# A change to a kernel

A Trainium2 kernel in raw Bass. Each change is traced through the code before it is run; then its result is given, and at the end why.

## The inputs

From the reference program:

~~~python
kernel_name = 'mk_adaln_ffn_d2_seqx_r4_6b55d6'
~~~

The reference program's inputs, by name, type and shape:

~~~text
x: float32 [16, 256, 512]
cond_2048: float32 [16, 512]
L0_cond_rms_weight: float32 [512]
L0_cond_Wk: float32 [512, 512]
L0_cond_Wo: float32 [512, 512]
L0_cond_ln_gamma: float32 [512]
L0_cond_ln_beta: float32 [512]
L0_ffn_w1: float32 [2048, 512]
L0_ffn_w2: float32 [2048, 512]
L0_ffn_w3: float32 [512, 2048]
L1_ffn_Wr: float32 [512, 8]
L1_ffn_We: float32 [8, 512, 512]
L1_ffn_be: float32 [8, 512]
~~~

## The kernel

This version passes the check below. Parts that the changes do not touch are left out, as marked.

~~~python
from contextlib import ExitStack
import concourse.bass as bass
from concourse import mybir
F32 = mybir.dt.float32
F32R = mybir.dt.float32r
# ... lines 6 to 11 stand in the diff
P = 128
QD = 32
NQ = P // QD
QMAX = 127.0
CLIP = 1e-5
RMS_EPS = 1e-6
def adaln_ffn_moe(nc, x, cond, taps, rms_w, WkT, WoT, gamma, beta, w1T, w2T, w3T, Wr, We, be, out):
    B, S, D = x.shape
    FF = w1T.shape[1]
    E = We.shape[0]
    K = taps.shape[1]
    TOK = B * S
    NT = TOK // P
    TB = S // P
    BLK = 8
    NBLK = B * BLK
    KD = D // P
    KF = FF // P
    CH = 512
    NC = FF // CH
    NI = D // NQ
    GI = 16
    NG = NI // GI
# ... lines 35 to 40 stand in the diff
        def sem(name):
            return ctx.enter_context(nc.semaphore(name))
        def dram(name, shape):
            return nc.dram_tensor(name, shape, F32, kind="Internal").ap()
        proj_d = dram("proj_scratch", (B, D))
# ... lines 46 to 51 stand in the diff
            n = 4 if dt in (F32, F32R) else 2
            size = n
            for s in shape[1:]:
                size *= s
            assert at >= 0 and at + size // 4 <= words, (name, at, size, words)
            return nc.alloc_sbuf_tensor_at(name, list(shape), dt, offset=base + 4 * at)
        a_x, a_w12, a_w3, a_T = 0, NT * D, NT * D + KD * FF, NT * D + KD * FF + KF * D // 2
        a_h = a_T + NI * WIN
        X = place("X", a_x, [P, NT, D])
        XP = place("XP", a_x, [P, NBLK, NI])
        W12 = place("W12", a_w12, [P, KD, 2 * FF], BF16)
# ... lines 63 to 73 left out
        a_s = a_h + 4 * FF
# ... lines 75 to 93 left out
        IDF = place("IDF", a, [P, P])
        IDB = place("IDB", a + P, [P, P], BF16)
        sm = place("sm", a + P + P // 2, [P, 96])
        R = place("R", a_w3, [P, D])
# ... lines 98 to 107 left out
        AMX = place("AMX", a_w3 + 7 * D + 3 * P + B, [P, B])
        ATT = place("ATT", a_w3 + 7 * D + 3 * P + 2 * B, [P, KD * B])
        DOT, KSS, KRS, SCO, ATC = (sm[:, 64 + i:65 + i] for i in range(5))
        GMX, GSM = sm[0:1, 70:70 + B], EROW[:, 2 * P:2 * P + B]
# ... lines 112 to 114 left out
        HMS, HR, HM, HO, HI, HQ, OD, RSTD = (col(8 + i) for i in range(8))
        MV = [sm[:, 32 + 2 * t:34 + 2 * t] for t in range(2)]
        BS = [sm[:, 36 + 6 * t:42 + 6 * t] for t in range(2)]
        WSUM, WMEAN, WSC = ([sm[:, 48 + 3 * i + w:49 + 3 * i + w] for w in range(3)] for i in range(3))
# ... lines 119 to 151 stand in the diff
        TR = [bank[4].bitcast(BF16), bank[5].bitcast(BF16)]
        DN = bank[6]
        TY = bank[7].bitcast(BF16)
        x_in = [sem(f"x_in{i}") for i in range(8)]
        att_in, wo_in, norm_in, taps_in, taps_out = sem("att_in"), sem("wo_in"), sem("norm_in"), sem("taps_in"), sem("taps_out")
        w_in = [[sem(f"w_in{w}_{c}") for c in range(4)] for w in range(3)]
        T_in, proj_out = sem("T_in"), sem("proj_out")
        pj_in = [sem(f"pj_in{t}") for t in range(2)]
        x1_out = [sem(f"x1_out{t}") for t in range(2)]
        xp_in, z_out = sem("xp_in"), sem("z_out")
        const = sem("const")
        repr_sum, repr_ev, repr_T, repr_Tev, keys_done = sem("repr_sum"), sem("repr_ev"), sem("repr_T"), sem("repr_Tev"), sem("keys_done")
        rwq_done, kss_done, dot_done, krs_done = sem("rwq_done"), sem("kss_done"), sem("dot_done"), sem("krs_done")
        sco_done, row_done, soft_v, soft_e, colT_done = sem("sco_done"), sem("row_done"), sem("soft_v"), sem("soft_e"), sem("colT_done")
        att_v, att_pe, att_copy, proj_pe, proj_ev = sem("att_v"), sem("att_pe"), sem("att_copy"), sem("proj_pe"), sem("proj_ev")
        att_pool = sem("att_pool")
        w_abs, w_tot, w_step, w_round, w_tern = (sem(n) for n in ("w_abs", "w_tot", "w_step", "w_round", "w_tern"))
        sum_done, stats_done, mv_done, gam_done, y_done, ymax_done = (sem(n) for n in ("sum_done", "stats_done", "mv_done", "gam_done", "y_done", "ymax_done"))
        ysq_done, rstd_done, yo_done, yi_done, yq_done = (sem(n) for n in ("ysq_done", "rstd_done", "yo_done", "yi_done", "yq_done"))
        yint_done, yqt_done, tr1_done, qyt_done = (sem(n) for n in ("yint_done", "yqt_done", "tr1_done", "qyt_done"))
        pool_a = sem("pool_a")
        g_done, u_done, silu_done, hm_done = (sem(n) for n in ("g_done", "u_done", "silu_done", "hm_done"))
        hsq_done, hmax_done, ho_done, hi_done, hq_done = (sem(n) for n in ("hsq_done", "hmax_done", "ho_done", "hi_done", "hq_done"))
        pool_h = sem("pool_h")
        hint_done, qh_done, tr2_done, qt_done, down_done, x1_done = (sem(n) for n in ("hint_done", "qh_done", "tr2_done", "qt_done", "down_done", "x1_done"))
# ... lines 177 to 189 stand in the diff
                slot(n, n % TB, n == 0, False)
            with eng.Fori(2, B - 1) as b:
                for t in range(TB):
                    slot(b * TB + t, t, False, False)
            for t in range(TB):
# ... lines 195 to 201 stand in the diff
            sp.dma_start(QB[:], bass.AP(cond.tensor, D, [[0, P], [1, D]])).then_inc(att_in, 16)
            for i in range(8):
                w = NT // 8
                sp.dma_start(X[:, w * i:w * i + w, :], x.rearrange("b (u p) d -> p (b u) d", p=P)[:, w * i:w * i + w, :]) \
                    .then_inc(x_in[i], 16)
            sp.dma_start(GAM[:], bass.AP(gamma.tensor, 0, [[0, P], [1, D]])).then_inc(norm_in, 16)
            sp.dma_start(BET[:], bass.AP(beta.tensor, 0, [[0, P], [1, D]])).then_inc(norm_in, 16)
            sp.wait_ge(const, 8)
            sp.dma_start(TZ[:, :, WIN - K:WIN], taps.rearrange("(k p) u -> p k u", p=P)).then_inc(taps_in, 16)
# ... lines 211 to 218 left out
            sp.dma_start(proj_d, PROJ[0:B, :]).then_inc(proj_out, 16)
            sp.wait_ge(proj_out, 16)
            def load_pj(n, t):
# ... lines 222 to 224 left out
                sp.dma_start(PJ[t][:], bass.AP(proj_d.tensor, b * D, [[0, P], [1, D]])).then_inc(pj_in[t], 16)
            def store_x1(n, t):
                sp.wait_ge(x1_done, n + 1)
                sp.dma_start(x1_d[bass.ds(n * P, P), :], X1[t][:]).then_inc(x1_out[t], 16)
            def load_xp(b):
                for t in range(TB):
                    sp.wait_ge(x1_out[t], 16 * b + 16)
                for j in range(NQ):
                    src = bass.AP(x1_d.tensor, b * S * D + j * NI, [[D, QD], [QD * D, BLK], [1, NI]])
                    sp.dma_start(XP[QD * j:QD * j + QD, bass.ds(b * BLK, BLK), :], src).then_inc(xp_in, 16)
# ... lines 235 to 238 left out
            for j in range(NQ):
                src = bass.AP(taps_d.tensor, j * NI * PADW, [[1, QD], [PADW, NI], [1, WIN]])
                sp.dma_start(T[QD * j:QD * j + QD, :, :], src).then_inc(T_in, 16)
# ... lines 242 to 245 left out
            with sp.Fori(1, B - 1) as b:
# ... lines 247 to 250 left out
                store_x1(b * TB, 0)
            store_x1(NT - 3, 1)
            load_xp(B - 2)
            store_x1(NT - 2, 0)
# ... lines 255 to 295 stand in the diff
            pool.memset(SELW[:], 1.0).then_inc(const, 1)
            pool.memset(MHALF, -0.5).then_inc(const, 1)
            pool.memset(TZ[:], 0.0).then_inc(const, 1)
            pool.wait_ge(const, 4)
            pool.affine_select(out=IDF[:], in_=ONES[:], compare_op=ALU.is_equal, fill=0.0, base=0,
                               pattern=[[-1, P]], channel_multiplier=1).then_inc(const, 1)
            pool.affine_select(out=SELW[:], in_=SELW[:], compare_op=ALU.is_ge, fill=0.0, base=QD * (P - NQ),
                               pattern=[[-QD, 2 * P - NQ]], channel_multiplier=1).then_inc(const, 1)
            pool.affine_select(out=MSK[:], in_=ONES[:, 0:B], compare_op=ALU.is_ge, fill=0.0, base=0,
                               pattern=[[-BLK, B]], channel_multiplier=1).then_inc(const, 1)
            pool.wait_ge(const, 7)
            pool.affine_select(out=SELW[:], in_=SELW[:], compare_op=ALU.is_ge, fill=0.0, base=QD - 1 - QD * (P - NQ),
                               pattern=[[QD, 2 * P - NQ]], channel_multiplier=-1)
            pool.affine_select(out=MSK[:], in_=MSK[:], compare_op=ALU.is_ge, fill=0.0, base=BLK - 1,
                               pattern=[[BLK, B]], channel_multiplier=-1)
            pool.tensor_copy(IDB[:], IDF[:]).then_inc(const, 1)
            pool.wait_ge(kss_done, 1)
            pool.tensor_scalar(KRS, KSS, 1.0 / D, RMS_EPS, ALU.mult, ALU.add).then_inc(att_pool, 1)
            pool.wait_ge(att_pool, 1)
            pool.tensor_tensor(KRS, KRS, MHALF, ALU.pow).then_inc(krs_done, 1)
            def reg(value):
                return value if isinstance(value, int) else pool.to_reg(value)
            def rstd(n, t):
# ... lines 319 to 321 left out
                pool.tensor_scalar(RSTD[t], MV[t][:, 1:2], 1.0, RMS_EPS, ALU.mult, ALU.add).then_inc(pool_a, 1)
                pool.wait_ge(pool_a, 7 * n + 1)
                pool.tensor_tensor(RSTD[t], RSTD[t], MHALF, ALU.pow).then_inc(rstd_done, 1)
            def y_scales(n, t):
# ... lines 326 to 330 left out
                pool.tensor_scalar(YR[t], YMS[t], 1.0 / D, RMS_EPS, ALU.mult, ALU.add).then_inc(pool_a, 1)
# ... lines 332 to 351 left out
            def h_scales(n, t):
# ... lines 353 to 360 left out
                pool.tensor_scalar(HR[t], HMS[t], OU[t], OU[t], ALU.mult, ALU.mult).then_inc(pool_h, 1)
                pool.wait_ge(const, 8)
                pool.wait_ge(pool_h, step2)
                pool.tensor_scalar(HR[t], HR[t], 1.0 / FF, RMS_EPS, ALU.mult, ALU.add).then_inc(pool_h, 1)
# ... lines 365 to 367 left out
                pool.tensor_tensor(HR[t], HR[t], OU[t], ALU.mult).then_inc(pool_h, 1)
                pool.wait_ge(pool_h, 7 * n + 4)
                pool.wait_ge(hmax_done, n + 1)
                pool.tensor_tensor(HO[t], HR[t], HM[t], ALU.mult).then_inc(pool_h, 1)
# ... lines 372 to 376 left out
                pool.tensor_scalar(HO[t], HO[t], 1.0 / QMAX, None, ALU.mult).then_inc(ho_done, 1)
                pool.wait_ge(hi_done, n + 1)
                pool.tensor_tensor(HQ[t], HR[t], HI[t], ALU.mult).then_inc(hq_done, 1)
                if not early(n):
                    pool.wait_ge(x1_done, n - 1)
                pool.tensor_tensor(OD[t], HO[t], WMEAN[2], ALU.mult).then_inc(pool_h, 1)
            rstd(0, 0)
            y_scales(0, 0)
            def slot(n, t, first, last):
                if not last:
                    rstd(n + 1, 1 - t)
                    y_scales(n + 1, 1 - t)
                h_scales(n, t)
            over_tiles(pool, slot)
            pool.wait_ge(x1_done, NT)
            pool.memset(BD[1][:], 0.0).then_inc(bd_zero, 1)
# ... lines 393 to 402 stand in the diff
            for w, (wT, st) in enumerate(((w1T, stage0), (w2T, stage1))):
                for c in range(KD):
                    act.dma_start(st[:, c, :], wT[P * c:P * c + P, :]).then_inc(w_in[w][c], 16)
            act.dma_start(WoS[:], WoT.rearrange("(k p) d -> p k d", p=P)).then_inc(wo_in, 16)
# ... lines 407 to 417 left out
            nc.scalar.copy(RT[:].rearrange("p k m -> p (k m)"), bank[7]).then_inc(repr_Tev, 1)
            act.wait_ge(keys_done, 1)
            nc.scalar.activation(KJ[:], bank[5], ACT.Square, accum_out=KSS).then_inc(kss_done, 1)
# ... lines 421 to 423 left out
            nc.scalar.copy(ATT[:], bank[7][:, 256:256 + KD * B]).then_inc(att_copy, 1)
            act.wait_ge(proj_pe, 1)
            nc.scalar.copy(PROJ[0:B, :], bank[4][0:B, :]).then_inc(proj_ev, 1)
# ... lines 427 to 433 left out
            def evac_tr1(n, t):
                act.wait_ge(tr1_done, n + 1)
                nc.scalar.copy(QyT[t][:].rearrange("p k m -> p (k m)"), TY[:, 0:D]).then_inc(qyt_done, 1)
# ... lines 437 to 449 left out
            def square_h(n, t):
                act.wait_ge(hm_done, NC * (n + 1))
                act.wait_ge(ysq_done, n + 2 if not (isinstance(n, int) and n == NT - 1) else NT)
# ... lines 453 to 455 left out
            def slot(n, t, first, last):
                silu(n, t, 0)
                silu(n, t, 1)
                if not first:
                    evac_tr2(n - 1)
                silu(n, t, 2)
                silu(n, t, 3)
                if not last:
                    square_y(n + 1, 1 - t)
                square_h(n, t)
                if not last:
                    evac_tr1(n + 1, 1 - t)
# ... lines 468 to 476 left out
            act.wait_ge(z_done, 4 * NG)
            def z_copy(n, t):
                if not early(n):
                    act.wait_ge(zt_pe, n - 1)
                nc.scalar.copy(ZC[t][:].rearrange("p q c -> p (q c)"),
                               XP[:, bass.ds(n * NQ, NQ), :].rearrange("p q c -> p (q c)")).then_inc(zc_done, 1)
            for t in range(TB):
                act.wait_ge(x1_out[t], 16 * B)
            z_copy(0, 0)
            z_copy(1, 1)
            with act.Fori(1, B) as b:
                z_copy(b * TB, 0)
# ... lines 489 to 509 stand in the diff
            nc.vector.tensor_tensor(RW[:], RW[:], QB[:], ALU.mult).then_inc(rwq_done, 1)
            def ternary(w):
                dve.wait_ge(w_tot, w + 1)
                if w == 2:
                    dve.wait_ge(ysq_done, 1)
                nc.vector.tensor_reduce(WSUM[w], bank[6][:, 4 * w:4 * w + 4], AX.X, ALU.add).then_inc(w_step, 1)
                dve.wait_ge(w_step, 3 * w + 1)
                nc.vector.tensor_scalar(WMEAN[w], WSUM[w], 1.0 / WCOUNT, CLIP, ALU.mult, ALU.max).then_inc(w_step, 1)
# ... lines 518 to 521 left out
                for c in range(4):
                    if w == 2:
                        dst = W3[:].rearrange("p k d -> p (k d)")[:, FF * c:FF * c + FF]
                    else:
                        dst = W12[:, c, FF * w:FF * w + FF]
                    if w or c:
                        dve.wait_ge(w_tern, 4 * w + c)
                    nc.vector.tensor_scalar(TMP[:], st[:, c, :], WSC[w], 1.0, ALU.mult, ALU.min).then_inc(w_round, 1)
                    dve.wait_ge(w_round, 4 * w + c + 1)
                    nc.vector.tensor_scalar(dst, TMP[:], -1.0, None, ALU.max).then_inc(w_tern, 1)
            ternary(0)
            dve.wait_ge(repr_sum, 1)
            nc.vector.tensor_copy(R[:], bank[5]).then_inc(repr_ev, 1)
# ... lines 535 to 537 left out
            nc.vector.tensor_tensor_reduce(QB[:], bank[5], RW[:], 1.0, 0.0, ALU.mult, ALU.add, DOT).then_inc(dot_done, 1)
            dve.wait_ge(dot_done, 1)
            dve.wait_ge(krs_done, 1)
            nc.vector.tensor_tensor(SCO, DOT, KRS, ALU.mult).then_inc(sco_done, 1)
            dve.wait_ge(row_done, 1)
            row = bank[7][0:1, 0:P].rearrange("o (b k) -> o b k", k=BLK)
            nc.vector.tensor_reduce(GMX, row, AX.X, ALU.max).then_inc(soft_v, 1)
# ... lines 545 to 629 left out
            def slot(n, t, first, last):
                h_mul(n, t, 0)
                if not last:
                    front_1(n + 1, 1 - t)
                h_mul(n, t, 1)
                if not last:
                    front_2(n + 1, 1 - t)
                h_mul(n, t, 2)
                if not last:
                    front_3(n + 1, 1 - t)
                h_mul(n, t, 3)
                if not last:
                    front_4(n + 1, 1 - t)
                h_max(n, t)
                if not last:
                    front_5(n + 1, 1 - t)
                h_quant(n, t)
                if not first:
                    x1_add(n - 1, 1 - t)
# ... lines 649 to 666 left out
            for t in range(TB):
                dve.wait_ge(x1_out[t], 16 * B)
            def z_turned(n, t):
                dve.wait_ge(zt_pe, n + 1)
                if not early(n):
                    dve.wait_ge(lg_done, n - 1)
                nc.vector.tensor_copy(ZT[t][:].rearrange("p j (q u) -> p q j u", q=NQ),
                                      bank[4 + t].rearrange("p (q j u) -> p q j u", q=NQ, j=NQ)).then_inc(zt_done, 1)
# ... lines 675 to 679 left out
            def wide(m):
                return m[:].rearrange("p (n o) -> p n o", o=1).broadcast_to([P, NT, E])
            step = [0]
            def v(i):
                step[0] += 1
                i.then_inc(route_v, 1)
                dve.wait_ge(route_v, step[0])
            dve.wait_ge(lg_done, NT)
            dve.wait_ge(route_p, 1)
            v(nc.vector.tensor_copy(CAND[:], IOE[:].bitcast(I32)))
            v(nc.vector.tensor_scalar(IOE[:], CAND[:], -float(E), None, ALU.add))
            v(nc.vector.tensor_copy(LG[:].rearrange("p n e -> p (n e)"), bank[6][:, 0:NR]))
            v(nc.vector.tensor_reduce(M1[:], LG[:], AX.X, ALU.max))
            v(nc.vector.tensor_tensor(OH1[:], LG[:], wide(M1), ALU.is_equal))
            v(nc.vector.tensor_tensor(CAND[:], OH1[:], IOE[:], ALU.mult))
            v(nc.vector.tensor_reduce(S1[:], CAND[:], AX.X, ALU.min))
            v(nc.vector.tensor_tensor(OH1[:], IOE[:], wide(S1), ALU.is_equal))
            v(nc.vector.scalar_tensor_tensor(out=L2[:], in0=OH1[:], scalar=-3e38, in1=LG[:], op0=ALU.mult, op1=ALU.add))
            v(nc.vector.tensor_reduce(M2[:], L2[:], AX.X, ALU.max))
            v(nc.vector.tensor_tensor(OH2[:], L2[:], wide(M2), ALU.is_equal))
            v(nc.vector.tensor_tensor(CAND[:], OH2[:], IOE[:], ALU.mult))
# ... lines 701 to 754 stand in the diff
            for n in range(NT):
                if n % (NT // 8) == 0:
                    pe.wait_ge(x_in[n // (NT // 8)], 16)
                o = P - NQ - NQ * n
                i = nc.tensor.matmul(bank[5], SELW[:, o:o + P], X[:, n, :], start=(n == 0), stop=(n == NT - 1))
# ... lines 760 to 777 left out
            nc.tensor.matmul(bank[7][0:1, 0:P], SCO, IDF[:], start=True, stop=True).then_inc(row_done, 1)
            pe.wait_ge(soft_v, 5)
            nc.tensor.matmul(bank[7][:, P:P + 1], ROWS[:], ONES[0:1, 0:1], start=True, stop=True).then_inc(colT_done, 1)
# ... lines 781 to 836 left out
            def slot(n, t, first, last):
                up(n, t, 0)
                up(n, t, 1)
                if not first:
                    turn_h(n - 1)
                up(n, t, 2)
                up(n, t, 3)
                if not first:
                    down(n - 1)
                if not last:
                    turn_y(n + 1, 1 - t)
# ... lines 848 to 871 left out
            pe.wait_ge(z_done, 4 * NG)
            pe.wait_ge(route_in, 16)
            def turn_z(n, t):
                pe.wait_ge(zc_done, n + 1)
# ... lines 876 to 880 left out
            def logits(n, t):
# ... lines 882 to 885 left out
                i.then_inc(lg_done, 1)
# ... lines 887 to 891 left out
            with pe.Fori(1, B - 1) as b:
                for t in range(TB):
                    turn_z(b * TB + t + 1, 1 - t)
                    logits(b * TB + t, t)
# ... lines 896 to 932 stand in the diff
    from concourse.bass_utils import run_bass_kernel_spmd
    arrays = {
        "x": inputs["x"],
        "cond": inputs["cond_2048"],
# ... lines 937 to 959 left out
~~~

## The check

Each version is built for the chip and then run in the instruction-level simulator with its race detector on. The run must end, and the outputs must be finite and agree with the reference within bounds. A version can fail by a data race, a semaphore race, a deadlock, NaN or inf, wrong values, a read of memory that it has not written, or a refusal by the build. The simulator fills memory that was never written with NaN and refuses most reads of bytes that still belong to an earlier tile.

## Change 1, to the kernel above

~~~diff
--- before.py
+++ after.py
@@ -6,6 +6,7 @@
 BF16 = mybir.dt.bfloat16
 I16 = mybir.dt.int16
 I32 = mybir.dt.int32
+U32 = mybir.dt.uint32
 ALU = mybir.AluOpType
 ACT = mybir.ActivationFunctionType
 AX = mybir.AxisListType
@@ -35,6 +36,12 @@
     WIN = 2 * QD
     PADW = 3 * QD
     WCOUNT = float(D * FF)
+    NK = 2 * NT
+    MT = NK + E
+    UN = 4
+    NGR = NT // UN
+    CC = NK // 4
+    assert MT % UN == 0
     assert S // BLK == QD and TB == 2 and KD == NQ and NBLK == P and K <= QD and D == CH
     ctx = ExitStack()
     with ctx:
@@ -46,6 +53,7 @@
         taps_d = dram("taps_scratch", (D, PADW))
         x1_d = dram("x1_scratch", (TOK, D))
         z_d = dram("z_scratch", (TOK, D))
+        y_d = dram("y_scratch", (2 * TOK + (2 * TOK // P + E) * P, D))
         base = (nc.sbuf_base + 31) // 32 * 32
         words = (nc.sbuf_usable_end - base) // 4
         def place(name, at, shape, dt=F32):
@@ -119,33 +127,65 @@
         MHALF = sm[:, 57:58]
         WPART = place("WPART", a_w3 + 7 * D + 3 * P + 2 * B + KD * B, [P, 12])
         NEXP = KD * D
-        WH = [place(f"WH{e}", 2 * e * NEXP, [P, KD, D], F32R) for e in range(E)]
-        WL = [place(f"WL{e}", (2 * e + 1) * NEXP, [P, KD, D], F32R) for e in range(E)]
-        a = 2 * E * NEXP
-        assert a <= a_T + NI * WIN // 2 and a + 2 * NEXP <= a_h
-        WST = [place(f"WST{i}", a + NEXP * i, [P, KD, D]) for i in range(2)]
-        ZR = [place(f"ZR{i}", a_h + D * i, [P, D]) for i in range(2)]
-        X1C = [place(f"X1C{i}", a_h + D * (2 + i), [P, D]) for i in range(2)]
-        ZH = [place(f"ZH{i}", a_h + D * (4 + i), [P, KD, P], F32R) for i in range(2)]
-        ZL = [place(f"ZL{i}", a_h + D * (6 + i), [P, KD, P], F32R) for i in range(2)]
-        BEV = place("BEV", a_h + 8 * D, [2, E * D])
+        W2 = place("W2", 0, [P, E, 2, KD, D], F32R)
+        def where(e):
+            return (e + E // 2) % E
+        WRAW = [place(f"WRAW{e}", (2 * where(e) + 1) * NEXP, [P, KD, D]) for e in range(E)]
+        a = a_T + NI * WIN // 2
+        assert a == 2 * E * NEXP and CC * P <= UN * D and a + 2 * UN * D <= a_h
+        AOH = [place(f"AOH{i}", a + CC * P // 2 * i, [P, CC, P], BF16) for i in range(2)]
+        ZR = [place(f"ZR{i}", a + UN * D + D * i, [P, D]) for i in range(UN)]
+        YS = [place(f"YS{i}", a_h + D * i, [P, D]) for i in range(UN)]
+        ZH = [place(f"ZH{i}", a_h + D * (UN + i), [P, KD, P], F32R) for i in range(2)]
+        ZL = [place(f"ZL{i}", a_h + D * (UN + 2 + i), [P, KD, P], F32R) for i in range(2)]
+        BEB = place("BEB", a_h + 8 * D, [P, E, D])
+        X1C = place("X1C", 0, [P, NT, D])
+        YC = [[place(f"YC{i}_{k}", NT * D + (2 * i + k) * UN * D, [P, UN, D]) for k in range(2)] for i in range(NGR // 2)]
         a = a_s
         ZC = [place(f"ZC{i}", a + D * i, [P, NQ, NI]) for i in range(2)]
         ZT = [place(f"ZT{i}", a + D * (2 + i), [P, NQ, NI]) for i in range(2)]
-        a += 4 * D
-        BEP = place("BEP", a_s, [2, E * D], F32R)
+        BOH = [place(f"BOH{i}", a + CC * MT * i, [P, CC, 2, MT], BF16) for i in range(2)]
+        a += CC * MT * 2
+        GE = place("GE", a, [1, MT, E])
+        a += MT * E
+        MW = (MT + 7) // 8 * 8
+        TEF, TEK, TSUM, TPAD, TTOK = (place(n, a + MW * i, [1 if i < 2 else P, MT]) for i, n in
+                                      enumerate(("TEF", "TEK", "TSUM", "TPAD", "TTOK")))
+        a += 5 * MW
+        TEXP, TPLC, IDG, IDS = (place(n, a + MW * i, [1 if i < 2 else P, MT], I32) for i, n in
+                                enumerate(("TEXP", "TPLC", "IDG", "IDS")))
+        a += 4 * MW
+        IXG, IXS = ([place(f"{n}{i}", a + 8 * (UN * j + i), [P, 1], I32) for i in range(UN)] for j, n in enumerate(("IXG", "IXS")))
+        a += 16 * UN
+        PADI = place("PADI", a, [P, MT], I32)
+        PADF = place("PADF", a + MW, [P, MT])
+        assert a + 2 * MW <= a_s + 8 * D
         NR = NT * E
         LG, L2, OH1, OH2, CAND, IOE = (place(n, a_s + 8 * D + NR * i, [P, NT, E]) for i, n in
                                        enumerate(("LG", "L2", "OH1", "OH2", "CAND", "IOE")))
+        SA, SB = LG, L2
         a = a_s + 8 * D + 6 * NR
-        GATE = place("GATE", a, [P, NR])
-        a += NR
         M1, M2, S1, S2, EX, P1, P2 = (place(n, a + NT * i, [P, NT]) for i, n in
                                       enumerate(("M1", "M2", "S1", "S2", "EX", "P1", "P2")))
-        WRS = place("WRS", a + 7 * NT, [P, KD, E])
-        BMK = place("BMK", a + 7 * NT + KD * E, [2, 2])
-        ONF = place("ONF", a + 7 * NT + KD * E + 8, [2, P])
-        ONR = place("ONR", a + 7 * NT + KD * E + 8 + P, [2, P], F32R)
+        a += 7 * NT
+        WRS = place("WRS", a, [P, KD, E])
+        a += KD * E
+        CNT = place("CNT", a, [P, NT, E], BF16)
+        TRI, ONB, IOSB = (place(n, a + NR // 2 + P // 2 * i, [P, P], BF16) for i, n in enumerate(("TRI", "ONB", "IOSB")))
+        a += NR // 2 + 3 * P // 2
+        IOS = place("IOS", a, [P, P], I32)
+        IOSF = place("IOSF", a + P, [P, P])
+        a += 2 * P
+        TEI = place("TEI", a, [P, E], I32)
+        TE, ENDA, ENDB, STA = (place(n, a + E * (1 + i), [P, E]) for i, n in enumerate(("TE", "ENDA", "ENDB", "STA")))
+        PIDI = place("PIDI", a + 5 * E, [P, 1], I32)
+        PIDX = place("PIDX", a + 6 * E, [P, 1])
+        a += 7 * E
+        POS, MTF = (place(n, a + NK * i, [P, NK]) for i, n in enumerate(("POS", "MTF")))
+        MTI = place("MTI", a + 2 * NK, [P, NK], I32)
+        SLB, MTB = (place(n, a + 3 * NK + NK // 2 * i, [P, NK], BF16) for i, n in enumerate(("SLB", "MTB")))
+        a += 4 * NK
+        assert a <= a_s + 8 * D + 5 * (D // 2) + 2 * D + FF // 2 + KD * PADW
         PS = ctx.enter_context(nc.psum_tensor("PS", [P, 8, CH], F32))
         bank = [PS[:, i, :] for i in range(8)]
         GP, UP = [bank[0], bank[2]], [bank[1], bank[3]]
@@ -177,13 +217,17 @@
         bd_zero, bd_done, conv_done, z_done = sem("bd_zero"), sem("bd_done"), sem("conv_done"), sem("z_done")
         zc_done, zt_pe, zt_done, lg_done = sem("zc_done"), sem("zt_pe"), sem("zt_done"), sem("lg_done")
         route_in, route_v, route_e = sem("route_in"), sem("route_v"), sem("route_e")
-        route_p = sem("route_p")
-        we_in = [sem(f"we_in{i}") for i in range(2)]
-        wh_done, wl_done, be_in, be_done, gate_done = sem("wh_done"), sem("wl_done"), sem("be_in"), sem("be_done"), sem("gate_done")
-        zr_in = [sem(f"zr_in{t}") for t in range(2)]
-        x1c_in = [sem(f"x1c_in{t}") for t in range(2)]
-        out_done = [sem(f"out_done{t}") for t in range(2)]
-        trz_done, zh_done, zl_done, exp_done, mix_done = (sem(n) for n in ("trz_done", "zh_done", "zl_done", "exp_done", "mix_done"))
+        route_p, cnt_done, pre_done = sem("route_p"), sem("cnt_done"), sem("pre_done")
+        oh_done, tab_done, slots_done = sem("oh_done"), sem("tab_done"), sem("slots_done")
+        we_in = [sem(f"we_in{e}") for e in range(E // 2)]
+        wh_done, wl_pool, wl_dve, be_in = sem("wh_done"), sem("wl_pool"), sem("wl_dve"), sem("be_in")
+        ix_done = sem("ix_done")
+        zr_in = [sem(f"zr_in{i}") for i in range(UN)]
+        y_out = [sem(f"y_out{i}") for i in range(UN)]
+        trz_done, zh_done, zl_done, exp_done, ys_done = (sem(n) for n in ("trz_done", "zh_done", "zl_done", "exp_done", "ys_done"))
+        x1c_in, yc_in = ([sem(f"{n}{i}") for i in range(NGR // 2)] for n in ("x1c_in", "yc_in"))
+        out_done = sem("out_done")
+        mix_a, mix_done = sem("mix_a"), sem("mix_done")
         block = ctx.enter_context(nc.Block())
         def over_tiles(eng, slot):
             for n in range(2 * TB):
@@ -195,7 +239,15 @@
                 slot(NT - TB + t, t, False, t == TB - 1)
         def early(n):
             return isinstance(n, int) and n < 2
-        EORD = [4, 5, 6, 7, 0, 1, 2, 3]
+        def over_slots(eng, slot):
+            for m in range(UN):
+                slot(m, m, True, False)
+            with eng.Fori(1, MT // UN - 1) as g:
+                for i in range(UN):
+                    slot(g * UN + i, i, False, False)
+            for m in range(MT - UN, MT):
+                slot(m, m % UN, False, True)
+        EP = 5
         @block.sync
         def _(sp):
             sp.dma_start(RW[:], bass.AP(rms_w.tensor, 0, [[0, P], [1, D]])).then_inc(att_in, 16)
@@ -255,41 +307,40 @@
             store_x1(NT - 1, 1)
             load_xp(B - 1)
             sp.dma_start(WRS[:], Wr.rearrange("(k p) e -> p k e", p=P)).then_inc(route_in, 16)
+            def load_expert(e):
+                sp.dma_start(WRAW[e][:], We[e].rearrange("(k p) f -> p k f", p=P)).then_inc(we_in[e % (E // 2)], 16)
+            sp.wait_ge(u_done, NC * NT)
+            load_expert(0)
+            load_expert(1)
+            sp.wait_ge(down_done, NT)
+            load_expert(2)
+            sp.wait_ge(bd_done, NG)
+            load_expert(3)
             sp.wait_ge(z_done, 4 * NG)
             with sp.Fori(0, B) as b:
                 for j in range(NQ):
                     dst = bass.AP(z_d.tensor, b * S * D + j * NI, [[D, QD], [QD * D, BLK], [1, NI]])
                     sp.dma_start(dst, XP[QD * j:QD * j + QD, bass.ds(b * BLK, BLK), :]).then_inc(z_out, 16)
-            sp.dma_start(BEV[:], bass.AP(be.tensor, 0, [[0, 2], [1, E * D]])).then_inc(be_in, 16)
-            for i, e in enumerate(EORD):
-                if i >= 2:
-                    sp.wait_ge(wl_done, i - 1)
-                sp.dma_start(WST[i % 2][:], We[e].rearrange("(k p) f -> p k f", p=P)).then_inc(we_in[i % 2], 16)
+            sp.dma_start(BEB[:].rearrange("p e d -> p (e d)"), bass.AP(be.tensor, 0, [[0, P], [1, E * D]])).then_inc(be_in, 16)
+            sp.wait_ge(zc_done, NT)
             sp.wait_ge(z_out, 16 * NQ * B)
-            def load_z(n, t):
-                if not early(n):
-                    sp.wait_ge(trz_done, n - 1)
-                sp.dma_start(ZR[t][:], z_d[bass.ds(n * P, P), :]).then_inc(zr_in[t], 16)
-            def load_x1(n, t):
-                if not early(n):
-                    sp.wait_ge(out_done[t], 16 * (n // 2) if isinstance(n, int) else 8 * (n - t))
-                sp.dma_start(X1C[t][:], x1_d[bass.ds(n * P, P), :]).then_inc(x1c_in[t], 16)
-            def store_out(n, t):
-                sp.wait_ge(mix_done, E * n + E)
-                dst = out.rearrange("b s d -> (b s) d")[bass.ds(n * P, P), :]
-                sp.dma_start(dst, X1C[t][:]).then_inc(out_done[t], 16)
-            for t in range(TB):
-                load_z(t, t)
-                load_x1(t, t)
-            with sp.Fori(0, B - 1) as b:
-                for t in range(TB):
-                    load_z(b * TB + t + 2, t)
-                    store_out(b * TB + t, t)
-                    load_x1(b * TB + t + 2, t)
-            for t in range(TB):
-                store_out(NT - TB + t, t)
-            for t in range(TB):
-                sp.wait_ge(out_done[t], 16 * B)
+            sp.wait_ge(wh_done, E // 2)
+            for e in range(E // 2, E):
+                load_expert(e)
+            sp.wait_ge(ys_done, MT)
+            def rows(t, first, g):
+                return t[bass.ds(first + g * UN * P, UN * P), :].rearrange("(u p) d -> p u d", p=P)
+            for g in range(NGR // 2):
+                sp.dma_start(X1C[:, UN * g:UN * g + UN, :], rows(x1_d, 0, g)).then_inc(x1c_in[g], 16)
+            for i in range(UN):
+                sp.wait_ge(y_out[i], 16 * (MT // UN))
+            for g in range(NGR):
+                if g >= NGR // 2:
+                    sp.wait_ge(mix_done, UN * (g - NGR // 2 + 1))
+                for k in range(2):
+                    sp.dma_start(YC[g % (NGR // 2)][k][:], rows(y_d, k * TOK, g)).then_inc(yc_in[g % (NGR // 2)], 16)
+                if g >= NGR // 2:
+                    sp.dma_start(X1C[:, UN * g:UN * g + UN, :], rows(x1_d, 0, g)).then_inc(x1c_in[g % (NGR // 2)], 16)
         @block.gpsimd
         def _(pool):
             pool.memset(ONES[:], 1.0).then_inc(const, 1)
@@ -393,10 +444,50 @@
             for t in range(TB):
                 pool.wait_ge(x1_out[t], 16 * B)
             pool.iota(IOE[:].bitcast(I32), pattern=[[0, NT], [1, E]], base=0, channel_multiplier=0).then_inc(route_p, 1)
-            pool.memset(ONF[:], 1.0).then_inc(route_p, 1)
-            pool.wait_ge(route_p, 2)
-            pool.affine_select(out=BMK[:], in_=ONF[:, 0:2], compare_op=ALU.is_equal, fill=0.0, base=0,
-                               pattern=[[-1, 2]], channel_multiplier=1).then_inc(route_p, 1)
+            pool.iota(IOS[:], pattern=[[1, P]], base=0, channel_multiplier=0).then_inc(route_p, 1)
+            pool.iota(PIDI[:], pattern=[[0, 1]], base=0, channel_multiplier=1).then_inc(route_p, 1)
+            pool.iota(PADI[:], pattern=[[P, MT]], base=2 * TOK + P, channel_multiplier=1).then_inc(route_p, 1)
+            pool.memset(ONB[:], 1.0).then_inc(route_p, 1)
+            pool.wait_ge(route_p, 5)
+            pool.affine_select(out=TRI[:], in_=ONB[:], compare_op=ALU.is_gt, fill=0.0, base=0,
+                               pattern=[[1, P]], channel_multiplier=-1).then_inc(route_p, 1)
+            for e in range(EP):
+                pool.wait_ge(wh_done, e + 1)
+                pool.tensor_tensor(W2[:, where(e), 1], WRAW[e][:], W2[:, where(e), 0].bitcast(F32), ALU.subtract).then_inc(wl_pool, 1)
+            pool.wait_ge(z_out, 16 * NQ * B)
+            def gather(m, i, n_ix):
+                used, ready = reg(m - UN + 1) if not (isinstance(m, int) and m < UN) else None, reg(n_ix + 1)
+                pool.wait_ge(slots_done, 1)
+                if used is not None:
+                    pool.wait_ge(trz_done, used)
+                pool.tensor_copy(IXG[i][:], IDG[:, bass.ds(m, 1)]).then_inc(ix_done, 1)
+                pool.wait_ge(slots_done, 1)
+                pool.wait_ge(ix_done, ready)
+                pool.indirect_dma_start(ZR[i][:], None, z_d, bass.IndirectOffsetOnAxis(IXG[i][:].bitcast(U32), 0)) \
+                    .then_inc(zr_in[i], 16)
+            def scatter(m, i, n_ix):
+                before = m // UN if isinstance(m, int) else None
+                sent = None if before == 0 else reg(16 * before if before is not None else 4 * (m - i))
+                done, ready = reg(m + 1), reg(n_ix + 1)
+                pool.wait_ge(slots_done, 1)
+                if sent is not None:
+                    pool.wait_ge(y_out[i], sent)
+                pool.tensor_copy(IXS[i][:], IDS[:, bass.ds(m, 1)]).then_inc(ix_done, 1)
+                pool.wait_ge(slots_done, 1)
+                pool.wait_ge(ix_done, ready)
+                pool.wait_ge(ys_done, done)
+                pool.indirect_dma_start(y_d, bass.IndirectOffsetOnAxis(IXS[i][:].bitcast(U32), 0), YS[i][:], None) \
+                    .then_inc(y_out[i], 16)
+            for m in range(UN - 1):
+                gather(m, m, m)
+            def slot(m, i, first, last):
+                ahead = UN - 1
+                if not last or m + ahead < MT:
+                    gather(m + ahead, (i + ahead) % UN, 2 * m + ahead)
+                    scatter(m, i, 2 * m + ahead + 1)
+                else:
+                    scatter(m, i, MT + m)
+            over_slots(pool, slot)
         @block.scalar
         def _(act):
             act.dma_start(WkS[:], WkT.rearrange("(k p) d -> p k d", p=P)).then_inc(att_in, 16)
@@ -489,21 +580,23 @@
                 z_copy(b * TB + 1, 1)
             act.wait_ge(route_v, 15)
             nc.scalar.activation(EX[:], M2[:], ACT.Exp).then_inc(route_e, 1)
-            for i, e in enumerate(EORD):
-                act.wait_ge(we_in[i % 2], 16 * (i // 2 + 1))
-                if e == EORD[4]:
+            for e in range(E):
+                act.wait_ge(we_in[e % (E // 2)], 16 * (2 * e // E + 1))
+                if e == 4:
                     act.wait_ge(z_out, 16 * NQ * B)
-                nc.scalar.copy(WH[e][:], WST[i % 2][:]).then_inc(wh_done, 1)
-            def z_high(n, t):
-                act.wait_ge(trz_done, n + 1)
-                if not early(n):
-                    act.wait_ge(exp_done, E * (n - 1))
+                nc.scalar.copy(W2[:, where(e), 0], WRAW[e][:]).then_inc(wh_done, 1)
+            def slot(m, i, first, last):
+                t = i % 2
+                act.wait_ge(trz_done, m + 1)
+                if not (first and m < 2):
+                    act.wait_ge(exp_done, m - 1)
                 nc.scalar.copy(ZH[t][:].rearrange("p k m -> p (k m)"), bank[4 + t]).then_inc(zh_done, 1)
-            z_high(0, 0)
-            z_high(1, 1)
-            with act.Fori(1, B) as b:
-                z_high(b * TB, 0)
-                z_high(b * TB + 1, 1)
+            over_slots(act, slot)
+            for g in range(NGR):
+                act.wait_ge(mix_done, UN * (g + 1))
+                dst = out.rearrange("b s d -> (b s) d")[UN * P * g:UN * P * g + UN * P, :].rearrange("(u p) d -> p u d", p=P)
+                act.dma_start(dst, X1C[:, UN * g:UN * g + UN, :]).then_inc(out_done, 16)
+            act.wait_ge(out_done, 16 * NGR)
         @block.vector
         def _(dve):
             dve.wait_ge(att_in, 48)
@@ -701,54 +794,111 @@
             v(nc.vector.tensor_reduce(S2[:], CAND[:], AX.X, ALU.min))
             v(nc.vector.tensor_tensor(OH2[:], IOE[:], wide(S2), ALU.is_equal))
             v(nc.vector.tensor_tensor(M2[:], M2[:], M1[:], ALU.subtract))
+            nc.vector.tensor_tensor(CNT[:], OH1[:], OH2[:], ALU.add).then_inc(cnt_done, 1)
+            dve.wait_ge(route_p, 6)
+            v(nc.vector.tensor_copy(IOSF[:], IOS[:]))
+            v(nc.vector.tensor_copy(IOSB[:], IOSF[:]))
+            v(nc.vector.tensor_copy(PIDX[:], PIDI[:]))
+            v(nc.vector.tensor_copy(PADF[:], PADI[:]))
             dve.wait_ge(route_e, 1)
             v(nc.vector.tensor_scalar(P1[:], EX[:], 1.0, None, ALU.add))
             v(nc.vector.reciprocal(P1[:], P1[:]))
             v(nc.vector.tensor_tensor(P2[:], P1[:], EX[:], ALU.mult))
-            v(nc.vector.tensor_tensor(OH1[:], OH1[:], wide(P1), ALU.mult))
-            v(nc.vector.tensor_tensor(OH2[:], OH2[:], wide(P2), ALU.mult))
-            v(nc.vector.tensor_tensor(GATE[:], OH1[:].rearrange("p n e -> p (n e)"), OH2[:].rearrange("p n e -> p (n e)"), ALU.add))
-            dve.wait_ge(be_in, 16)
-            dve.wait_ge(route_p, 3)
-            nc.vector.tensor_copy(ONR[:], ONF[:]).then_inc(be_done, 1)
-            nc.vector.tensor_copy(BEP[:], BEV[:]).then_inc(be_done, 1)
-            dve.wait_ge(be_done, 2)
-            nc.vector.tensor_tensor(BEV[:], BEV[:], BEP[:].bitcast(F32), ALU.subtract).then_inc(be_done, 1)
-            dve.wait_ge(be_done, 3)
-            nc.vector.tensor_scalar(BEV[:], BEV[:], BMK[:, 1:2], None, ALU.mult).then_inc(be_done, 1)
-            dve.wait_ge(be_done, 4)
-            nc.vector.scalar_tensor_tensor(out=BEP[:], in0=BEP[:].bitcast(F32), scalar=BMK[:, 0:1], in1=BEV[:],
-                                           op0=ALU.mult, op1=ALU.add).then_inc(be_done, 1)
-            for i, e in enumerate(EORD):
-                dve.wait_ge(wh_done, i + 1)
-                nc.vector.tensor_tensor(WL[e][:], WST[i % 2][:], WH[e][:].bitcast(F32), ALU.subtract).then_inc(wl_done, 1)
-            def z_low(n, t):
-                dve.wait_ge(zh_done, n + 1)
-                if not early(n):
-                    dve.wait_ge(exp_done, E * (n - 1))
+            dve.wait_ge(pre_done, 2)
+            PRE, TOT = (bank[i][:, 0:NR].rearrange("p (n e) -> p n e", e=E) for i in (4, 5))
+            v(nc.vector.tensor_copy(SA[:], TOT))
+            src, dst, d = SA, SB, 1
+            while d < NT:
+                nc.vector.tensor_copy(dst[:, 0:d, :], src[:, 0:d, :])
+                v(nc.vector.tensor_tensor(dst[:, d:NT, :], src[:, d:NT, :], src[:, 0:NT - d, :], ALU.add))
+                src, dst, d = dst, src, 2 * d
+            upto = src
+            v(nc.vector.tensor_scalar(TEI[:], upto[:, NT - 1, :], 1.0 / P, 0.5 - 0.5 / P, ALU.mult, ALU.add))
+            v(nc.vector.tensor_copy(TE[:], TEI[:]))
+            v(nc.vector.tensor_copy(ENDA[:], TEI[:]))
+            src, dst, d = ENDA, ENDB, 1
+            while d < E:
+                nc.vector.tensor_copy(dst[:, 0:d], src[:, 0:d])
+                v(nc.vector.tensor_tensor(dst[:, d:E], src[:, d:E], src[:, 0:E - d], ALU.add))
+                src, dst, d = dst, src, 2 * d
+            END = src
+            v(nc.vector.tensor_tensor(STA[:], END[:], TE[:], ALU.subtract))
+            v(nc.vector.tensor_tensor(upto[:], upto[:], TOT, ALU.subtract))
+            v(nc.vector.tensor_tensor(upto[:], upto[:], PRE, ALU.add))
+            v(nc.vector.scalar_tensor_tensor(out=upto[:], in0=STA[:].rearrange("p (o e) -> p o e", o=1).broadcast_to([P, NT, E]),
+                                             scalar=float(P), in1=upto[:], op0=ALU.mult, op1=ALU.add))
+            for k, oh in enumerate((OH1, OH2)):
+                v(nc.vector.tensor_tensor(CAND[:], oh[:], upto[:], ALU.mult))
+                v(nc.vector.tensor_reduce(POS[:, NT * k:NT * k + NT], CAND[:], AX.X, ALU.add))
+            v(nc.vector.tensor_scalar(MTI[:], POS[:], 1.0 / P, 0.5 / P - 0.5, ALU.mult, ALU.add))
+            v(nc.vector.tensor_copy(MTF[:], MTI[:]))
+            nc.vector.tensor_copy(MTB[:], MTI[:])
+            v(nc.vector.scalar_tensor_tensor(out=SLB[:], in0=MTF[:], scalar=-float(P), in1=POS[:], op0=ALU.mult, op1=ALU.add))
+            for q in range(NK // CC):
+                h = q % 2
+                cols = slice(CC * q, CC * q + CC)
+                if q >= 2:
+                    dve.wait_ge(tab_done, q - 1)
+                def along(t, n):
+                    return t[:, cols].rearrange("p (c o) -> p c o", o=1).broadcast_to([P, CC, n])
+                def over(t, first, n):
+                    return t[:, first:first + n].rearrange("p (o n) -> p o n", o=1).broadcast_to([P, CC, n])
+                v(nc.vector.tensor_tensor(BOH[h][:, :, 0, :], over(IOSB, 0, MT), along(MTB, MT), ALU.is_equal))
+                nc.vector.tensor_tensor(AOH[h][:], over(IOSB, 0, P), along(SLB, P), ALU.is_equal).then_inc(oh_done, 1)
+                v(nc.vector.tensor_scalar(BOH[h][:, :, 1, :], BOH[h][:, :, 0, :], PIDX[:, 0:1], None, ALU.mult))
+                number = IOSB[:, CC * q + 1:CC * q + CC + 1].rearrange("p (c o) -> p c o", o=1).broadcast_to([P, CC, MT])
+                nc.vector.tensor_tensor(BOH[h][:, :, 0, :], BOH[h][:, :, 0, :], number, ALU.mult).then_inc(oh_done, 1)
+            v(nc.vector.tensor_tensor(GE[:], IOSF[0:1, 0:MT].rearrange("p (m o) -> p m o", o=1).broadcast_to([1, MT, E]),
+                                      END[0:1, :].rearrange("p (o e) -> p o e", o=1).broadcast_to([1, MT, E]), ALU.is_ge))
+            v(nc.vector.tensor_reduce(TEF[:], GE[:], AX.X, ALU.add))
+            v(nc.vector.tensor_scalar(TEF[:], TEF[:], float(E - 1), None, ALU.min))
+            v(nc.vector.tensor_copy(TEXP[:], TEF[:]))
+            v(nc.vector.tensor_scalar(TEK[:], TEF[:], E / 2 - 0.5, -float(E), ALU.is_ge, ALU.mult))
+            v(nc.vector.scalar_tensor_tensor(out=TPLC[:], in0=TEF[:], scalar=E / 2, in1=TEK[:], op0=ALU.add, op1=ALU.add))
+            dve.wait_ge(tab_done, NK // CC)
+            NUM, PART = bank[7][:, 0:MT], bank[7][:, MT:2 * MT]
+            v(nc.vector.tensor_copy(TSUM[:], PART))
+            v(nc.vector.scalar_tensor_tensor(out=TSUM[:], in0=NUM, scalar=float(P), in1=TSUM[:], op0=ALU.mult, op1=ALU.add))
+            v(nc.vector.scalar_tensor_tensor(out=TPAD[:], in0=NUM, scalar=0.5, in1=PADF[:], op0=ALU.is_lt, op1=ALU.mult))
+            v(nc.vector.scalar_tensor_tensor(out=IDS[:], in0=TSUM[:], scalar=-float(P), in1=TPAD[:], op0=ALU.add, op1=ALU.add))
+            v(nc.vector.tensor_scalar(TTOK[:], NUM, NT + 0.5, -float(TOK), ALU.is_ge, ALU.mult))
+            v(nc.vector.tensor_tensor(TTOK[:], TTOK[:], TSUM[:], ALU.add))
+            nc.vector.tensor_scalar(IDG[:], TTOK[:], -float(P), 0.0, ALU.add, ALU.max).then_inc(slots_done, 1)
+            for e in range(EP, E):
+                dve.wait_ge(wh_done, e + 1)
+                nc.vector.tensor_tensor(W2[:, where(e), 1], WRAW[e][:], W2[:, where(e), 0].bitcast(F32), ALU.subtract).then_inc(wl_dve, 1)
+            def z_low(m, t, early):
+                dve.wait_ge(zh_done, m + 1)
+                if not early:
+                    dve.wait_ge(exp_done, m - 1)
                 nc.vector.tensor_tensor(ZL[t][:].rearrange("p k m -> p (k m)"), bank[4 + t],
                                         ZH[t][:].rearrange("p k m -> p (k m)").bitcast(F32), ALU.subtract).then_inc(zl_done, 1)
-            def mix(n, t):
-                for e in range(E):
-                    dve.wait_ge(exp_done, E * n + e + 1)
-                    if e == 0:
-                        dve.wait_ge(x1c_in[t], 16 * (n // 2 + 1) if isinstance(n, int) else 8 * (n - t) + 16)
-                    else:
-                        dve.wait_ge(mix_done, E * n + e)
-                    nc.vector.scalar_tensor_tensor(out=X1C[t][:], in0=bank[e % 4], scalar=GATE[:, bass.ds(n * E + e, 1)],
-                                                   in1=X1C[t][:], op0=ALU.mult, op1=ALU.add).then_inc(mix_done, 1)
-            z_low(0, 0)
-            z_low(1, 1)
-            mix(0, 0)
-            z_low(2, 0)
-            mix(1, 1)
-            with dve.Fori(1, B - 1) as b:
-                for t in range(TB):
-                    z_low(b * TB + t + 1, 1 - t)
-                    mix(b * TB + t, t)
-            z_low(NT - 1, 1)
-            mix(NT - 2, 0)
-            mix(NT - 1, 1)
+            dve.wait_ge(be_in, 16)
+            z_low(0, 0, True)
+            def slot(m, i, first, last):
+                if not last or m + 1 < MT:
+                    z_low(m + 1, (i + 1) % 2, first and m + 1 < 2)
+                e = dve.value_load(TEXP[0:1, bass.ds(m, 1)], min_val=0, max_val=E - 1)
+                dve.wait_ge(exp_done, m + 1)
+                if not first:
+                    dve.wait_ge(y_out[i], 16 * (m // UN) if isinstance(m, int) else 4 * (m - i))
+                nc.vector.tensor_tensor(YS[i][:], bank[i], BEB[:, bass.ds(e, 1), :].rearrange("p o d -> p (o d)"),
+                                        ALU.add).then_inc(ys_done, 1)
+            over_slots(dve, slot)
+            for g in range(NGR):
+                yc = YC[g % (NGR // 2)]
+                half = g // (NGR // 2)
+                dve.wait_ge(x1c_in[g % (NGR // 2)], 16 * (half + 1))
+                dve.wait_ge(yc_in[g % (NGR // 2)], 32 * (half + 1))
+                for u in range(UN):
+                    n = UN * g + u
+                    nc.vector.scalar_tensor_tensor(out=X1C[:, n, :], in0=yc[0][:, u, :], scalar=P1[:, n:n + 1], in1=X1C[:, n, :],
+                                                   op0=ALU.mult, op1=ALU.add).then_inc(mix_a, 1)
+                for u in range(UN):
+                    n = UN * g + u
+                    dve.wait_ge(mix_a, n + 1)
+                    nc.vector.scalar_tensor_tensor(out=X1C[:, n, :], in0=yc[1][:, u, :], scalar=P2[:, n:n + 1], in1=X1C[:, n, :],
+                                                   op0=ALU.mult, op1=ALU.add).then_inc(mix_done, 1)
         @block.tensor
         def _(pe):
             pe.wait_ge(const, 8)
@@ -896,37 +1046,42 @@
             turn_z(NT - 1, 1)
             logits(NT - 2, 0)
             logits(NT - 1, 1)
-            def turn_r(n, t):
-                pe.wait_ge(zr_in[t], 16 * (n // 2 + 1) if isinstance(n, int) else 8 * (n - t) + 16)
-                if not early(n):
-                    pe.wait_ge(zl_done, n - 1)
+            pe.wait_ge(cnt_done, 1)
+            pe.wait_ge(route_p, 6)
+            cnt = CNT[:].rearrange("p n e -> p (n e)")
+            nc.tensor.matmul(bank[4][:, 0:NR], TRI[:], cnt, start=True, stop=True).then_inc(pre_done, 1)
+            nc.tensor.matmul(bank[5][:, 0:NR], ONB[:], cnt, start=True, stop=True).then_inc(pre_done, 1)
+            for q in range(NK // CC):
+                pe.wait_ge(oh_done, 2 * q + 2)
+                for c in range(CC):
+                    i = nc.tensor.matmul(bank[7][:, 0:2 * MT], AOH[q % 2][:, c, :], BOH[q % 2][:, c, :, :].rearrange("p v m -> p (v m)"),
+                                         start=(q == 0 and c == 0), stop=(q == NK // CC - 1 and c == CC - 1))
+                i.then_inc(tab_done, 1)
+            def turn_r(m, i, early):
+                t = i % 2
+                pe.wait_ge(zr_in[i], 16 * (m // UN + 1) if isinstance(m, int) else 4 * (m - i) + 16)
+                if not early:
+                    pe.wait_ge(zl_done, m - 1)
                 for k in range(KD):
-                    i = nc.tensor.transpose(bank[4 + t][:, P * k:P * k + P], ZR[t][:, P * k:P * k + P], IDF[:])
-                i.then_inc(trz_done, 1)
-            def experts(n, t):
-                pe.wait_ge(zl_done, n + 1)
-                for e in range(E):
-                    if not (isinstance(n, int) and n == 0 and e < 4):
-                        pe.wait_ge(mix_done, E * n + e - 3)
-                    for k in range(KD):
-                        for m, (zz, ww) in enumerate(((ZH, WH), (ZH, WL), (ZL, WH))):
-                            nc.tensor.matmul(bank[e % 4], zz[t][:, k, :], ww[e][:, k, :], start=(k == 0 and m == 0), stop=False)
-                    nc.tensor.matmul(bank[e % 4], ONR[:], BEP[:, D * e:D * e + D], start=False, stop=True).then_inc(exp_done, 1)
-            pe.wait_ge(lg_done, NT)
-            turn_r(0, 0)
-            pe.wait_ge(be_done, 5)
-            pe.wait_ge(wl_done, E)
-            turn_r(1, 1)
-            experts(0, 0)
-            turn_r(2, 0)
-            experts(1, 1)
-            with pe.Fori(1, B - 1) as b:
-                for t in range(TB):
-                    turn_r(b * TB + t + 1, 1 - t)
-                    experts(b * TB + t, t)
-            turn_r(NT - 1, 1)
-            experts(NT - 2, 0)
-            experts(NT - 1, 1)
+                    x = nc.tensor.transpose(bank[4 + t][:, P * k:P * k + P], ZR[i][:, P * k:P * k + P], IDF[:])
+                x.then_inc(trz_done, 1)
+            pe.wait_ge(slots_done, 1)
+            turn_r(0, 0, True)
+            pe.wait_ge(wl_pool, EP)
+            pe.wait_ge(wl_dve, E - EP)
+            def slot(m, i, first, last):
+                if not last or m + 1 < MT:
+                    turn_r(m + 1, (i + 1) % UN, first and m + 1 < 2)
+                q = pe.value_load(TPLC[0:1, bass.ds(m, 1)], min_val=0, max_val=E - 1)
+                pe.wait_ge(zl_done, m + 1)
+                if not first:
+                    pe.wait_ge(ys_done, m - UN + 1)
+                for k in range(KD):
+                    for n, (zz, part) in enumerate(((ZH, 0), (ZH, 1), (ZL, 0))):
+                        x = nc.tensor.matmul(bank[i], zz[i % 2][:, k, :], W2[:, bass.ds(q, 1), part, k, :].rearrange("p o d -> p (o d)"),
+                                             start=(k == 0 and n == 0), stop=(k == KD - 1 and n == 2))
+                x.then_inc(exp_done, 1)
+            over_slots(pe, slot)
 def kernel(**inputs):
     import numpy as np
     import concourse.bacc as bacc
~~~

### Trace

1. Hunks in order.
- Adds U32; constants NK, MT, UN, NGR, CC; DRAM scratch y_d.
- SBUF: WH/WL/WST replaced by W2 and WRAW (WRAW[e] over the low part of W2[where(e)]); new AOH, ZR[4], YS[4], BEB, X1C, YC, BOH, GE and slot tables; CNT, TRI, ONB, IOS*, POS, MT*, SLB.
- Semaphores for routing, slots, gather, scatter, mix; over_slots; EP = 5.
- sync: early expert loads, BEB load, late X1C/YC loads.
- pool: iotas, TRI, low parts for e < 5, indirect gather and scatter.
- act: high parts, ZH slot, output stores.
- dve: prefix sums, one-hot tables, z_low, YS, final mix.
- pe: matmuls into banks 4, 5, 7; turn_r; register-indexed expert matmuls into bank[i].

2. Numbers. `D == CH` gives D = 512, KD = 4; NBLK = 128 gives B = 16; S = 256; TOK = 4096; NT = 32; EORD gives E = 8; four silu chunks give FF = 2048. NK = 64, MT = 72, NGR = 8, CC = 16, NR = 256, NEXP = 2048. a_w12 = 16384, a_w3 = 24576, a_T = 28672, a_h = 36864, a_s = 45056 words. `a = a_T + 4096 = 32768 = 2*8*2048` holds; a + 4096 = 36864 <= a_h holds. From a_s: BOH 2304, GE 576, five tables 360, four tables 288, index tiles 64, pads 144: 3736 <= 4096. Second group: 1536+224+32+128+192+256+56+256 = 2680 against 1280+1024+1024+384 = 3712. BEB spans a_h+4096..a_s exactly. YC: 16384 + 8*2048 = 32768. The asserts hold.

3. Early expert loads: which bytes do they overwrite? where(0..3) = 4..7, so WRAW[0] = 18432..20480, WRAW[1] = 22528..24576 (inside W12, waited by `u_done, NC*NT`), WRAW[2] = 26624..28672 (W3, `down_done, NT`), WRAW[3] = 30720..32768 (T, `bd_done, NG`). The T readers are in lines left out; BD building is the named reader. WRAW[4..7] lie in 2048..16384 (XP): loaded after `zc_done, NT` and `z_out, 16*NQ*B`, which cover z_copy's reads and the z_d stores' reads of XP. The high parts for e < 4 are copied after `route_v, 15`, well after the convolution; e == 4 waits z_out, and `route_v, 15` also covers z_copy, since DVE had waited `lg_done, NT`.

4. we_in[e % 4]: could the second load meet the first wait? Act waits 16*(2e//8+1): 16 for e < 4, 32 after. The second load on each semaphore is issued only after `sp.wait_ge(wh_done, E // 2)`, so after act passed all four waits at 16. Only one increment can meet each value.

5. route_v counts. `route_v, 15` still names the M2−M1 step; additions come after. CNT reads OH1 and OH2 after v waits. The scan: `tensor_copy(dst[:, 0:d])` has no increment, the following add has, and v waits on it; DVE's queue is FIFO and the copy is followed by an op that is waited. Copy and add write disjoint columns. The write of dst over the previous src follows a v wait. MTB is likewise followed by a waited SLB op. P2 reads EX after route_e. SA = LG overwrites after all LG reads were waited.

6. One-hot loop. q = 0: BOH[...0] written (v), AOH (oh_done 1), BOH[...1] (v, reads 0), BOH[...0] rescaled (oh_done 2). PE waits 2q+2. For q = 2, `tab_done >= 1` frees buffer 0; q = 3 waits 2. `number` reaches IOSB column 64 at most. Values up to 127 are exact in bf16. AOH sits at 32768..34816, ZR at 34816..36864: disjoint. BOH overlays ZC/ZT, last read by turn_z and logits; DVE has waited `lg_done, NT`.

7. PSUM. Banks 4 and 5: PE writes PRE/TOT after cnt_done, which follows all z_turned reads. DVE reads TOT and PRE before the tables; turn_r(0) rewrites bank 4 after `slots_done`. Bank 7: 144 columns, one group of 64 matmuls, read after `tab_done, 4`. Each DVE op takes one PSUM input (PART is copied first). ZH by act and ZL by dve read bank 4+t in turn, ordered by zh_done; the next transpose waits `zl_done, m-1`, e.g. turn_r(2) waits 1 = z_low(0). bank[i] is rewritten after `ys_done, m-3`: m = 4 waits 1.

8. Index arithmetic. Count 128: 1+0.496 rounds to 1; count 129: 1.504 gives 2; count 0 gives 0. POS 127: 0.992−0.496 = 0.496 gives 0; POS 128 gives 0.504, 1. These rely on rounding in the fp32-to-int write; the ternary code perhaps rounds by conversion to bf16, which would not settle it, and the Trainium skill does not say. Filled slot: TSUM = 128(c+1)+p, IDS = 128c+p, the row k*TOK + n*128 + p. Empty slot: IDS = −128 + 8192+128+128m+p, at most 17407; y_d has 8192+9216 = 17408 rows. All indices are unique. IDG subtracts TOK for NUM >= 33; empty slots read row 0, written. Rows 0..8191 are each written once. TPLC: e=0 gives 4, e=4 gives 0, matching where.

9. ix_done order. Prologue gathers 0..2 wait 1, 2, 3. Slot m: gather waits 2m+4, scatter 2m+5. m = 68 (last, 71 < 72): 140, 141. m = 69: MT+m+1 = 142; then 143, 144 = total. IXG[i] rewrite: gather(m) waits `trz_done, m-3`, transpose m−4, which followed zr_in of that slot, so the earlier DMA has finished. IXS[i]: `y_out[i]` 4*(m−i) = 16*(m//4). YS[i] rewrite waits the same value. One DMA per semaphore is in flight.

10. Deadlock? Pool slot m: gather(m+3) needs trz m, i.e. turn_r(m−1), issued in PE slot m−2; scatter(m) needs ys m+1, needing exp(m), needing turn_r(m+1) first on PE, needing gather(m+1), issued earlier. DVE slot m: z_low(m+1) needs zh(m+1): act waits trz m+2 and exp m, both available. Pool's low parts need wh_done 5, which needs load 4, after wh_done 4 and z_out. No cycle. value_load on DVE follows v waits on TEXP; on PE it follows slots_done.

11. Final phase. X1C 0..8192 and YC overlay W2 after `ys_done, MT`, which follows the last expert matmul; X1C upper half likewise. g >= 4 reloads wait `mix_done, 4(g-3)`, which follows DVE's waits at 16 and 32. yc_in takes two DMAs per wait of 32, the full sum. y_d reads wait 16*18 on each y_out. out_done is waited only at its total, 128. x1_d was finished earlier. BEB and YS overlay the h region after z_done.

12. Operands. Pool reads SBUF only; indirect DMAs are on GpSimd; WRAW loads are float32 to float32, no cast on sync. The pool low-part write is in place over WRAW[e] under the name W2, reading a high part ordered by wh_done; PE reads after wl_pool 5 and wl_dve 3.

13. No ordering fault, cycle or unwritten read was found in the printed lines. The riskiest new accesses are the early WRAW loads over W12, W3 and T, closed by the u_done, down_done and bd_done waits, and the index-tile reuse, closed by `trz_done, used` and `y_out[i], sent`. Residual risk lies in the builder's handling of register-indexed operands and rounding. The forecast is a pass.

Verdict before the run: it passes the check (chance of passing: 57 in 100).

### Result

The version passed the check.

## Why change 1 passed

A near version failed with a data race:

~~~text
RaceCondition: Single-core race (core 0)
WRITE(y_scratch) without proper synchronization with prior op WRITE(y_scratch) that updates y_out0 to 288, but this WRITE only waited on y_out0 >= 272. Both are SDMA packets (numbered per (queue, engine) ring, over the whole run, in the order their producers registered them): prior is packet #140 on SWDGE queue 0 (qPoolDynamic) engine 0; current is packet #141 on SWDGE queue 0 (qPoolDynamic) engine 0: same ring (engine 0), but no packet from #140 up to (not including) #141 carries DMB or WB, and a bit on the later packet itself orders nothing before it. Remedy: DMB or WB on the earlier packet  [cut]
[cut]
~~~

From that version to this one (the hunks that bear on the fault; 2 others are left out):

~~~diff
--- before.py
+++ after.py
@@ -54,5 +54,5 @@
         x1_d = dram("x1_scratch", (TOK, D))
         z_d = dram("z_scratch", (TOK, D))
-        y_d = dram("y_scratch", (2 * TOK + P, D))
+        y_d = dram("y_scratch", (2 * TOK + (2 * TOK // P + E) * P, D))
         base = (nc.sbuf_base + 31) // 32 * 32
         words = (nc.sbuf_usable_end - base) // 4
@@ -157,5 +157,8 @@
         a += 4 * MW
         IXG, IXS = ([place(f"{n}{i}", a + 8 * (UN * j + i), [P, 1], I32) for i in range(UN)] for j, n in enumerate(("IXG", "IXS")))
-        assert a + 16 * UN <= a_s + 8 * D
+        a += 16 * UN
+        PADI = place("PADI", a, [P, MT], I32)
+        PADF = place("PADF", a + MW, [P, MT])
+        assert a + 2 * MW <= a_s + 8 * D
         NR = NT * E
         LG, L2, OH1, OH2, CAND, IOE = (place(n, a_s + 8 * D + NR * i, [P, NT, E]) for i, n in
@@ -443,7 +446,8 @@
             pool.iota(IOE[:].bitcast(I32), pattern=[[0, NT], [1, E]], base=0, channel_multiplier=0).then_inc(route_p, 1)
             pool.iota(IOS[:], pattern=[[1, P]], base=0, channel_multiplier=0).then_inc(route_p, 1)
-            pool.iota(PIDI[:], pattern=[[2 * TOK + P, 2]], base=0, channel_multiplier=1).then_inc(route_p, 1)
+            pool.iota(PIDI[:], pattern=[[0, 1]], base=0, channel_multiplier=1).then_inc(route_p, 1)
+            pool.iota(PADI[:], pattern=[[P, MT]], base=2 * TOK + P, channel_multiplier=1).then_inc(route_p, 1)
             pool.memset(ONB[:], 1.0).then_inc(route_p, 1)
-            pool.wait_ge(route_p, 4)
+            pool.wait_ge(route_p, 5)
             pool.affine_select(out=TRI[:], in_=ONB[:], compare_op=ALU.is_gt, fill=0.0, base=0,
                                pattern=[[1, P]], channel_multiplier=-1).then_inc(route_p, 1)
@@ -792,8 +796,9 @@
             v(nc.vector.tensor_tensor(M2[:], M2[:], M1[:], ALU.subtract))
             nc.vector.tensor_tensor(CNT[:], OH1[:], OH2[:], ALU.add).then_inc(cnt_done, 1)
-            dve.wait_ge(route_p, 5)
+            dve.wait_ge(route_p, 6)
             v(nc.vector.tensor_copy(IOSF[:], IOS[:]))
             v(nc.vector.tensor_copy(IOSB[:], IOSF[:]))
             v(nc.vector.tensor_copy(PIDX[:], PIDI[:]))
+            v(nc.vector.tensor_copy(PADF[:], PADI[:]))
             dve.wait_ge(route_e, 1)
             v(nc.vector.tensor_scalar(P1[:], EX[:], 1.0, None, ALU.add))
@@ -855,5 +860,5 @@
             v(nc.vector.tensor_copy(TSUM[:], PART))
             v(nc.vector.scalar_tensor_tensor(out=TSUM[:], in0=NUM, scalar=float(P), in1=TSUM[:], op0=ALU.mult, op1=ALU.add))
-            v(nc.vector.tensor_scalar(TPAD[:], NUM, 0.5, PIDX[:, 1:2], ALU.is_lt, ALU.mult))
+            v(nc.vector.scalar_tensor_tensor(out=TPAD[:], in0=NUM, scalar=0.5, in1=PADF[:], op0=ALU.is_lt, op1=ALU.mult))
             v(nc.vector.scalar_tensor_tensor(out=IDS[:], in0=TSUM[:], scalar=-float(P), in1=TPAD[:], op0=ALU.add, op1=ALU.add))
             v(nc.vector.tensor_scalar(TTOK[:], NUM, NT + 0.5, -float(TOK), ALU.is_ge, ALU.mult))
~~~

The exposed place is the scatter into `y_d`. Of the earlier scatters it waits only for those on its own semaphore (`pool.wait_ge(y_out[i], sent)`), so scatters of neighbouring tiles are unordered and must write disjoint rows.

Filled slots have unique rows below 8192. Empty slots get theirs from `pool.iota(PADI[:], pattern=[[P, MT]], base=2 * TOK + P, channel_multiplier=1)`, through `PADF` and `TPAD`. The row is 8192 + 128m + p, at most 17407, and `y_d` has 8192 + 72·128 = 17408 rows.

The near version multiplied by `PIDX[:, 1:2]`, which sent empty slots of every tile to row 8192 + p. In its message, the write that raises `y_out0` to 288 is the 18th scatter on `y_out[0]`, tile 68. The later write is likely tile 69's scatter on `y_out[1]`. Pool had seen only 272 = 16·17, the value waited for before tile 68.

The deciding rule is that one ring does not by itself order two DMAs that write the same bytes; here no wait proved the first one complete. The message states it, and so does the Trainium skill, "DMA: Bandwidth & Descriptors". The message proposes barrier bits, whereas the skill places those bits inside the descriptor generators.

The `YC` loads read only rows below 8192, so the raced rows are never read. A chip run: not run.

The trace in hindsight. Step 8 decided it: the empty-slot row 8192 + 128m + p is unique and at most 17407 in 17408 rows. Step 13 did not rank this among the riskiest accesses, though the near version failed there.



Some steps rested on left-out lines: step 3 (the readers of `T`), step 6 (`turn_z` and `logits` as last readers) and step 11 (overlays of the h region). Step 8's "rounds by conversion to bf16" is wrong: `TMP`, whose type is not printed, is int16, so the ternary code rounds in the same kind of fp32-to-int write.

The pass settles, for the simulator only, the fp32-to-int rounding, the register-indexed operands and step 5's copies without an increment. On the chip these are not run.

To carry over. When a change adds indirect scatters that wait only on their own slot's semaphore, compute the destination row of every slot, padding included. Check that scatters in flight together write disjoint rows and that the largest index fits the tensor.
